# Prologue reshuffle: x loads and weight preparation on other queues, a third batch convolved ahead, projections moved in the early cycles, and a new order of the Winograd product steps

A Trainium2 kernel in Tile, reviewed for correctness before it was run.

## The reference

~~~python
import numpy as np
import jax
import jax.numpy as jnp
def _softmax(x, axis=-1):
    return jax.nn.softmax(x, axis=axis)
def _gelu(x):
    return jax.nn.gelu(x, approximate=True)
def _silu(x):
    return jax.nn.silu(x)
def _sigmoid(x):
    return jax.nn.sigmoid(x)
def _layernorm(x, axis=-1, eps=1e-5):
    m = jnp.mean(x, axis=axis, keepdims=True)
    v = jnp.var(x, axis=axis, keepdims=True)
    return (x - m) / jnp.sqrt(v + eps)
def _scatter_add(tgt, idx, src, axis=0):
    return tgt.at[idx].add(src)
def _segment_sum(src, seg, n):
    return jax.ops.segment_sum(src, seg, n)
kernel_name = 'mk_conv_seq_d2_conv_nchw1024_16bafa'
def setup_inputs(seed: int = 0):
    np.random.seed(seed)
    _w = jnp.asarray
    def _rec_inputs():
        import jax
        import jax.numpy as jnp
        _gk = jax.random.key(seed)
        x = -0.0003929 + 0.9999 * jax.random.normal(jax.random.fold_in(_gk, 1), (16, 1024, 32, 32), jnp.float32)
        return x
    x = _rec_inputs()
    def _L0_conv_setup():
        import jax, jax.numpy as jnp
        import numpy as np
        B, CIN, H, W = (16, 1024, 32, 32)
        WIDTH = 256
        OUT = 1024
        HEADS = WIDTH // 8
        KS = 3
        def unfold3x3(x):
            xp = jnp.pad(x, ((0, 0), (0, 0), (1, 1), (1, 1)))
            h, w = (x.shape[2], x.shape[3])
            patches = [xp[:, :, i:i + h, j:j + w] for i in range(KS) for j in range(KS)]
            return jnp.stack(patches, axis=2)
        def bn(x, s, b):
            return x * s[None, :, None, None] + b[None, :, None, None]
        def conv1x1(x, w):
            return jnp.einsum('bchw,oc->bohw', x, w)
        def self_att(x, wq, bnq_s, bnq_b, wk, bnk_s, bnk_b, wv, bnv_s, bnv_b, pos_h, pos_w, bnatt_s, bnatt_b):
            b, c, h, w = x.shape
            d = c // HEADS
            q = jax.nn.relu(bn(conv1x1(x, wq), bnq_s, bnq_b))
            k = jax.nn.relu(bn(conv1x1(x, wk), bnk_s, bnk_b))
            v = bn(conv1x1(x, wv), bnv_s, bnv_b)
            unfold_k = unfold3x3(k)
            pos = (pos_h + pos_w).reshape(1, c, KS * KS, 1, 1)
            kp = (unfold_k + pos).reshape(b, HEADS, d, KS * KS, h, w)
            qh = q.reshape(b, HEADS, d, h, w)
            attn = jnp.einsum('bgdhw,bgdkhw->bgkhw', qh, kp)
            attn = jax.nn.softmax(attn, axis=2)
            v_unf = unfold3x3(v).reshape(b, HEADS, d, KS * KS, h, w)
            out = jnp.einsum('bgdkhw,bgkhw->bgdhw', v_unf, attn).reshape(b, c, h, w)
            return jax.nn.relu(bn(out, bnatt_s, bnatt_b))
        key = jax.random.key(seed)
        ks = jax.random.split(key, 16)
        f = lambda k, shp, scale: jax.random.normal(k, shp, dtype=jnp.float32) * scale
        inp = {'x': f(ks[0], (B, CIN, H, W), 1.0), 'w_conv1': f(ks[1], (WIDTH, CIN), 1.0 / np.sqrt(CIN)), 'bn1_s': jnp.ones((WIDTH,), jnp.float32), 'bn1_b': jnp.zeros((WIDTH,), jnp.float32), 'wq': f(ks[2], (WIDTH, WIDTH), 1.0 / np.sqrt(WIDTH)), 'bnq_s': jnp.ones((WIDTH,), jnp.float32), 'bnq_b': jnp.zeros((WIDTH,), jnp.float32), 'wk': f(ks[3], (WIDTH, WIDTH), 1.0 / np.sqrt(WIDTH)), 'bnk_s': jnp.ones((WIDTH,), jnp.float32), 'bnk_b': jnp.zeros((WIDTH,), jnp.float32), 'wv': f(ks[4], (WIDTH, WIDTH), 1.0 / np.sqrt(WIDTH)), 'bnv_s': jnp.ones((WIDTH,), jnp.float32), 'bnv_b': jnp.zeros((WIDTH,), jnp.float32), 'pos_h': f(ks[5], (WIDTH, KS, 1), 1.0), 'pos_w': f(ks[6], (WIDTH, 1, KS), 1.0), 'bnatt_s': jnp.ones((WIDTH,), jnp.float32), 'bnatt_b': jnp.zeros((WIDTH,), jnp.float32), 'w_conv3': f(ks[7], (OUT, WIDTH), 1.0 / np.sqrt(WIDTH)), 'bn3_s': jnp.ones((OUT,), jnp.float32), 'bn3_b': jnp.zeros((OUT,), jnp.float32)}
        return inp
    _L0_conv_all = _L0_conv_setup()
    _L0_conv_in = {k: v for k, v in _L0_conv_all.items() if k in ('w_conv1', 'bn1_s', 'bn1_b', 'wq', 'bnq_s', 'bnq_b', 'wk', 'bnk_s', 'bnk_b', 'wv', 'bnv_s', 'bnv_b', 'pos_h', 'pos_w', 'bnatt_s', 'bnatt_b', 'w_conv3', 'bn3_s', 'bn3_b', )}
    del _L0_conv_all
    def _L1_conv_setup():
        import jax, jax.numpy as jnp
        import numpy as np
        EPS = 1e-05
        def _conv(x, w, stride=1, padding=0):
            return jax.lax.conv_general_dilated(x, w, window_strides=(stride, stride), padding=((padding, padding), (padding, padding)), dimension_numbers=('NCHW', 'OIHW', 'NCHW'))
        def _bn(x, gamma, beta, mean, var):
            inv = gamma / jnp.sqrt(var + EPS)
            return x * inv[None, :, None, None] + (beta - mean * inv)[None, :, None, None]
        key = jax.random.key(seed)
        ks = jax.random.split(key, 16)
        B, Cin, H, W = (64, 1024, 28, 28)
        width, Cout = (256, 1024)
        d = {}
        d['x'] = jax.random.normal(ks[0], (B, Cin, H, W), jnp.float32)
        d['w1'] = jax.random.normal(ks[1], (width, Cin, 1, 1), jnp.float32) * 0.03
        d['w2'] = jax.random.normal(ks[2], (width, width, 3, 3), jnp.float32) * 0.02
        d['w3'] = jax.random.normal(ks[3], (Cout, width, 1, 1), jnp.float32) * 0.03
        for i, c in [(1, width), (2, width), (3, Cout)]:
            d[f'g{i}'] = jnp.ones((c,), jnp.float32)
            d[f'b{i}'] = jnp.zeros((c,), jnp.float32)
            d[f'm{i}'] = jax.random.normal(ks[4 + i], (c,), jnp.float32) * 0.1
            d[f'v{i}'] = jax.random.uniform(ks[8 + i], (c,), jnp.float32, 0.5, 1.5)
        return d
    _L1_conv_all = _L1_conv_setup()
    _L1_conv_in = {k: v for k, v in _L1_conv_all.items() if k in ('w1', 'w2', 'w3', 'g1', 'b1', 'm1', 'v1', 'g2', 'b2', 'm2', 'v2', 'g3', 'b3', 'm3', 'v3', )}
    del _L1_conv_all
    return {
        "x": x,
        "L0_conv_w_conv1": _L0_conv_in["w_conv1"],
        "L0_conv_bn1_s": _L0_conv_in["bn1_s"],
        "L0_conv_bn1_b": _L0_conv_in["bn1_b"],
        "L0_conv_wq": _L0_conv_in["wq"],
        "L0_conv_bnq_s": _L0_conv_in["bnq_s"],
        "L0_conv_bnq_b": _L0_conv_in["bnq_b"],
        "L0_conv_wk": _L0_conv_in["wk"],
        "L0_conv_bnk_s": _L0_conv_in["bnk_s"],
        "L0_conv_bnk_b": _L0_conv_in["bnk_b"],
        "L0_conv_wv": _L0_conv_in["wv"],
        "L0_conv_bnv_s": _L0_conv_in["bnv_s"],
        "L0_conv_bnv_b": _L0_conv_in["bnv_b"],
        "L0_conv_pos_h": _L0_conv_in["pos_h"],
        "L0_conv_pos_w": _L0_conv_in["pos_w"],
        "L0_conv_bnatt_s": _L0_conv_in["bnatt_s"],
        "L0_conv_bnatt_b": _L0_conv_in["bnatt_b"],
        "L0_conv_w_conv3": _L0_conv_in["w_conv3"],
        "L0_conv_bn3_s": _L0_conv_in["bn3_s"],
        "L0_conv_bn3_b": _L0_conv_in["bn3_b"],
        "L1_conv_w1": _L1_conv_in["w1"],
        "L1_conv_w2": _L1_conv_in["w2"],
        "L1_conv_w3": _L1_conv_in["w3"],
        "L1_conv_g1": _L1_conv_in["g1"],
        "L1_conv_b1": _L1_conv_in["b1"],
        "L1_conv_m1": _L1_conv_in["m1"],
        "L1_conv_v1": _L1_conv_in["v1"],
        "L1_conv_g2": _L1_conv_in["g2"],
        "L1_conv_b2": _L1_conv_in["b2"],
        "L1_conv_m2": _L1_conv_in["m2"],
        "L1_conv_v2": _L1_conv_in["v2"],
        "L1_conv_g3": _L1_conv_in["g3"],
        "L1_conv_b3": _L1_conv_in["b3"],
        "L1_conv_m3": _L1_conv_in["m3"],
        "L1_conv_v3": _L1_conv_in["v3"],
    }
def reference(x, L0_conv_w_conv1, L0_conv_bn1_s, L0_conv_bn1_b, L0_conv_wq, L0_conv_bnq_s, L0_conv_bnq_b, L0_conv_wk, L0_conv_bnk_s, L0_conv_bnk_b, L0_conv_wv, L0_conv_bnv_s, L0_conv_bnv_b, L0_conv_pos_h, L0_conv_pos_w, L0_conv_bnatt_s, L0_conv_bnatt_b, L0_conv_w_conv3, L0_conv_bn3_s, L0_conv_bn3_b, L1_conv_w1, L1_conv_w2, L1_conv_w3, L1_conv_g1, L1_conv_b1, L1_conv_m1, L1_conv_v1, L1_conv_g2, L1_conv_b2, L1_conv_m2, L1_conv_v2, L1_conv_g3, L1_conv_b3, L1_conv_m3, L1_conv_v3):
    import jax
    import jax.numpy as jnp
    def _L0_conv_ref(x, w_conv1, bn1_s, bn1_b, wq, bnq_s, bnq_b, wk, bnk_s, bnk_b, wv, bnv_s, bnv_b, pos_h, pos_w, bnatt_s, bnatt_b, w_conv3, bn3_s, bn3_b):
        import jax, jax.numpy as jnp
        import numpy as np
        B, CIN, H, W = (16, 1024, 32, 32)
        WIDTH = 256
        OUT = 1024
        HEADS = WIDTH // 8
        KS = 3
        def unfold3x3(x):
            xp = jnp.pad(x, ((0, 0), (0, 0), (1, 1), (1, 1)))
            h, w = (x.shape[2], x.shape[3])
            patches = [xp[:, :, i:i + h, j:j + w] for i in range(KS) for j in range(KS)]
            return jnp.stack(patches, axis=2)
        def bn(x, s, b):
            return x * s[None, :, None, None] + b[None, :, None, None]
        def conv1x1(x, w):
            return jnp.einsum('bchw,oc->bohw', x, w)
        def self_att(x, wq, bnq_s, bnq_b, wk, bnk_s, bnk_b, wv, bnv_s, bnv_b, pos_h, pos_w, bnatt_s, bnatt_b):
            b, c, h, w = x.shape
            d = c // HEADS
            q = jax.nn.relu(bn(conv1x1(x, wq), bnq_s, bnq_b))
            k = jax.nn.relu(bn(conv1x1(x, wk), bnk_s, bnk_b))
            v = bn(conv1x1(x, wv), bnv_s, bnv_b)
            unfold_k = unfold3x3(k)
            pos = (pos_h + pos_w).reshape(1, c, KS * KS, 1, 1)
            kp = (unfold_k + pos).reshape(b, HEADS, d, KS * KS, h, w)
            qh = q.reshape(b, HEADS, d, h, w)
            attn = jnp.einsum('bgdhw,bgdkhw->bgkhw', qh, kp)
            attn = jax.nn.softmax(attn, axis=2)
            v_unf = unfold3x3(v).reshape(b, HEADS, d, KS * KS, h, w)
            out = jnp.einsum('bgdkhw,bgkhw->bgdhw', v_unf, attn).reshape(b, c, h, w)
            return jax.nn.relu(bn(out, bnatt_s, bnatt_b))
        residual = x
        h = jax.nn.relu(bn(conv1x1(x, w_conv1), bn1_s, bn1_b))
        h = self_att(h, wq, bnq_s, bnq_b, wk, bnk_s, bnk_b, wv, bnv_s, bnv_b, pos_h, pos_w, bnatt_s, bnatt_b)
        h = bn(conv1x1(h, w_conv3), bn3_s, bn3_b)
        return jax.nn.relu(h + residual)
    def _L1_conv_ref(x, w1, w2, w3, g1, b1, m1, v1, g2, b2, m2, v2, g3, b3, m3, v3):
        import jax, jax.numpy as jnp
        import numpy as np
        EPS = 1e-05
        def _conv(x, w, stride=1, padding=0):
            return jax.lax.conv_general_dilated(x, w, window_strides=(stride, stride), padding=((padding, padding), (padding, padding)), dimension_numbers=('NCHW', 'OIHW', 'NCHW'))
        def _bn(x, gamma, beta, mean, var):
            inv = gamma / jnp.sqrt(var + EPS)
            return x * inv[None, :, None, None] + (beta - mean * inv)[None, :, None, None]
        out = jax.nn.relu(_bn(_conv(x, w1), g1, b1, m1, v1))
        out = jax.nn.relu(_bn(_conv(out, w2, stride=1, padding=1), g2, b2, m2, v2))
        out = _bn(_conv(out, w3), g3, b3, m3, v3)
        return jax.nn.relu(out + x)
    def _gn(v, G=32, eps=1e-5):
        B_, C_, H_, W_ = v.shape
        g = v.reshape(B_, G, C_ // G, H_, W_)
        m = jnp.mean(g, axis=(2, 3, 4), keepdims=True)
        s = jnp.var(g, axis=(2, 3, 4), keepdims=True)
        return ((g - m) / jnp.sqrt(s + eps)).reshape(v.shape)
    def _ln_c(v, eps=1e-6):
        m = jnp.mean(v, axis=1, keepdims=True)
        s = jnp.var(v, axis=1, keepdims=True)
        return (v - m) / jnp.sqrt(s + eps)
    def _ln_t(v, eps=1e-5):
        m = jnp.mean(v, axis=-1, keepdims=True)
        s = jnp.var(v, axis=-1, keepdims=True)
        return (v - m) / jnp.sqrt(s + eps)
    def _to_tokens(v):
        B_, C_, H_, W_ = v.shape
        return v.reshape(B_, C_, H_ * W_).transpose(0, 2, 1)
    def _from_tokens(t, like):
        B_, C_, H_, W_ = like.shape
        return t.transpose(0, 2, 1).reshape(B_, C_, H_, W_)
    x = _L0_conv_ref(x, L0_conv_w_conv1, L0_conv_bn1_s, L0_conv_bn1_b, L0_conv_wq, L0_conv_bnq_s, L0_conv_bnq_b, L0_conv_wk, L0_conv_bnk_s, L0_conv_bnk_b, L0_conv_wv, L0_conv_bnv_s, L0_conv_bnv_b, L0_conv_pos_h, L0_conv_pos_w, L0_conv_bnatt_s, L0_conv_bnatt_b, L0_conv_w_conv3, L0_conv_bn3_s, L0_conv_bn3_b)
    x = _L1_conv_ref(x, L1_conv_w1, L1_conv_w2, L1_conv_w3, L1_conv_g1, L1_conv_b1, L1_conv_m1, L1_conv_v1, L1_conv_g2, L1_conv_b2, L1_conv_m2, L1_conv_v2, L1_conv_g3, L1_conv_b3, L1_conv_m3, L1_conv_v3)
    return x
~~~

## The kernel before

This version passed the check below.

~~~python
from contextlib import ExitStack
import concourse.bass as bass
import concourse.tile as tile
from concourse import mybir
from concourse._compat import with_exitstack
from concourse.ap import AP
F32 = mybir.dt.float32
AF = mybir.ActivationFunctionType
ALU = mybir.AluOpType
AX = mybir.AxisListType
P = 128
B, C, H, W = 16, 1024, 32, 32
HW = H * W
WID = 256
NC = C // P
NW = WID // P
HALF = HW // 2
HROWS = H // 2
KK = 9
HEAD_DIM = 8
EPS = 1e-5
RELU = AF.Relu
XSTREAM = 4
NJ = 4
JROWS = H // NJ
JPIX = JROWS * W
PW = W + 2
HALO = (JROWS + 2) * PW
NPOS = 4
G = P // HEAD_DIM
NH = NW * G
NU = 4
NT = H // 2
TILES = NT * NT
_PARAMS = [
    ("L0_conv_bn1_s", NW), ("L0_conv_bn1_b", NW),
    ("L0_conv_bnq_s", NW), ("L0_conv_bnq_b", NW),
    ("L0_conv_bnk_s", NW), ("L0_conv_bnk_b", NW),
    ("L0_conv_bnv_s", NW), ("L0_conv_bnv_b", NW),
    ("L0_conv_bnatt_s", NW), ("L0_conv_bnatt_b", NW),
    ("L0_conv_bn3_s", NC), ("L0_conv_bn3_b", NC),
    ("L1_conv_g1", NW), ("L1_conv_g2", NW), ("L1_conv_g3", NC),
    ("L1_conv_b1", NW), ("L1_conv_b2", NW), ("L1_conv_b3", NC),
    ("L1_conv_m1", NW), ("L1_conv_m2", NW), ("L1_conv_m3", NC),
    ("L1_conv_v1", NW), ("L1_conv_v2", NW), ("L1_conv_v3", NC),
    ("L0_conv_pos_h", 3 * NW), ("L0_conv_pos_w", 3 * NW),
]
_COL = {}
_NPAR = 0
for _n, _k in _PARAMS:
    _COL[_n] = _NPAR
    _NPAR += _k
_NBN = NW + NW + NC
@with_exitstack
def sa_bottleneck_kernel(ctx: ExitStack, tc: tile.TileContext, x, w1t, wqkvt, w3t, u1t, u2t, u3t, params, out):
    nc = tc.nc
    ctx.enter_context(tc.manual_schedule())
    const = ctx.enter_context(tc.tile_pool(name="const", bufs=1))
    wpool = ctx.enter_context(tc.tile_pool(name="wpool", bufs=3))
    xpool = ctx.enter_context(tc.tile_pool(name="xpool", bufs=XSTREAM))
    rpool = ctx.enter_context(tc.tile_pool(name="rpool", bufs=NC))
    hpool = ctx.enter_context(tc.tile_pool(name="hpool", bufs=3))
    apool = ctx.enter_context(tc.tile_pool(name="apool", bufs=1))
    ppool = ctx.enter_context(tc.tile_pool(name="ppool", bufs=4))
    zpool = ctx.enter_context(tc.tile_pool(name="zpool", bufs=1))
    psum = ctx.enter_context(tc.tile_pool(name="psum", bufs=4, space=bass.MemoryType.PSUM))
    dram = ctx.enter_context(tc.tile_pool(name="dram", bufs=1, space=bass.MemoryType.DRAM))
    xs, xr = {}, {}
    def load_x(b, c):
        if b < B:
            t = xpool.tile([P, HW], F32, tag="x", name=f"x_{b}_{c}")
            nc.gpsimd.dma_start(t, x[b, c * P : (c + 1) * P, :])
            xs[b, c] = t
    def load_residual(b, c):
        if b < B:
            t = rpool.tile([P, HW], F32, tag="r", name=f"r_{b}_{c}")
            nc.gpsimd.dma_start(t, x[b, c * P : (c + 1) * P, :])
            xr[b, c] = t
    par = const.tile([P, _NPAR], F32, tag="par", name="par")
    nc.scalar.dma_start(par, params)
    uw = dram.tile([NU, P, NW, NU, WID], F32, tag="uw", name="uw")
    ws = dram.tile([2, P, NW, C], F32, tag="ws", name="ws")
    queue, ready = [], []
    def fetch(name, b):
        t = wpool.tile([P, 2048], F32, tag="w", name=f"{name}_{b}")
        if name[0] == "U":
            i = int(name[1])
            nc.sync.dma_start(t, uw[i].rearrange("p m j o -> p (m j o)"))
            ready.append((name, b, t.rearrange("p (m j o) -> p m j o", m=NW, j=NU)))
            return
        if name in ("w3", "u3"):
            nc.sync.dma_start(t, ws[name == "u3"].rearrange("p n o -> p (n o)"))
            ready.append((name, b, t.rearrange("p (n o) -> p n o", n=NW)))
            return
        src, n = {"w1": (w1t, WID), "wqkv": (wqkvt, 3 * WID), "u1": (u1t, WID)}[name]
        chunks = src.shape[0] // P
        view = t[:, : chunks * n].rearrange("p (c n) -> p c n", n=n)
        nc.sync.dma_start(view, src.rearrange("(c p) n -> p c n", p=P))
        ready.append((name, b, view))
    def more_weights():
        if queue:
            fetch(*queue.pop(0))
    def take(name, b):
        at, of, t = ready.pop(0)
        assert (at, of) == (name, b), (at, of, name, b)
        return t
    def col(name, j, n=1):
        return par[:, _COL[name] + j : _COL[name] + j + n]
    def bn_block(name):
        return par[:, _COL[name] : _COL[name] + _NBN]
    bn_inv = const.tile([P, _NBN], F32, tag="bn_inv", name="bn_inv")
    bn_sh = const.tile([P, _NBN], F32, tag="bn_sh", name="bn_sh")
    bn_a = const.tile([P, _NBN], F32, tag="bn_a", name="bn_a")
    bn_r = const.tile([P, _NBN], F32, tag="bn_r", name="bn_r")
    bn_t = const.tile([P, _NBN], F32, tag="bn_t", name="bn_t")
    nc.vector.tensor_scalar(bn_a, bn_block("L1_conv_v1"), EPS, None, ALU.add)
    nc.scalar.activation(bn_r, bn_a, AF.Sqrt)
    nc.vector.reciprocal(bn_t, bn_r)
    nc.vector.tensor_mul(bn_t, bn_t, bn_a)
    nc.vector.tensor_add(bn_t, bn_t, bn_r)
    nc.vector.tensor_scalar(bn_t, bn_t, 0.5, None, ALU.mult)
    nc.vector.reciprocal(bn_r, bn_t)
    nc.vector.tensor_mul(bn_inv, bn_r, bn_block("L1_conv_g1"))
    nc.vector.tensor_mul(bn_t, bn_inv, bn_block("L1_conv_m1"))
    nc.vector.tensor_sub(bn_sh, bn_block("L1_conv_b1"), bn_t)
    members = const.tile([P, G], F32, tag="members", name="members")
    nc.gpsimd.memset(members, 1.0)
    for base, sign in ((0, 1), (HEAD_DIM - 1, -1)):
        nc.gpsimd.affine_select(
            out=members,
            in_=members,
            compare_op=ALU.is_ge,
            fill=0.0,
            base=base,
            pattern=[[-sign * HEAD_DIM, G]],
            channel_multiplier=sign,
        )
    offsets = const.tile([P, NW, NPOS], F32, tag="offsets", name="offsets")
    pos = const.tile([P, NW, G, NPOS], F32, tag="pos", name="pos")
    for n in range(NW):
        for half, name in enumerate(("L0_conv_pos_h", "L0_conv_pos_w")):
            nc.vector.tensor_tensor(
                offsets[:, n, 2 * half : 2 * half + 2],
                col(name, 3 * n, 2),
                col(name, 3 * n + 2).to_broadcast([P, 2]),
                ALU.subtract,
            )
        nc.vector.tensor_tensor(
            pos[:, n],
            members.unsqueeze(2).to_broadcast([P, G, NPOS]),
            offsets[:, n].unsqueeze(1).to_broadcast([P, G, NPOS]),
            ALU.mult,
        )
    ones = const.tile([P, P], F32, tag="ones", name="ones")
    nc.gpsimd.memset(ones, 1.0)
    eye = const.tile([P, P], F32, tag="eye", name="eye")
    nc.gpsimd.affine_select(
        out=eye, in_=ones, compare_op=ALU.is_equal, fill=0.0, base=0, pattern=[[-1, P]], channel_multiplier=1
    )
    def scaled_weights(which, src, scale):
        t = ppool.tile([P, NW, C], F32, tag="t", name="scaled")
        nc.scalar.dma_start(t, src.rearrange("(n p) o -> p n o", p=P))
        diag = ppool.tile([P, 2 * HW], F32, tag="t", name="diag")[:, :C]
        nc.vector.tensor_tensor(
            diag.rearrange("p (o m) -> p o m", m=P),
            eye.unsqueeze(1).to_broadcast([P, NC, P]),
            scale.unsqueeze(2).to_broadcast([P, NC, P]),
            ALU.mult,
        )
        row = psum.tile([P, C], F32, tag="ps", name="row")
        for half in range(2):
            nc.tensor.matmul(row[:, halves(half)], ones, diag[:, halves(half)], start=True, stop=True)
        for n in range(NW):
            nc.vector.tensor_tensor(t[:, n, :], t[:, n, :], row, ALU.mult)
        nc.scalar.dma_start(ws[which], t)
    def spread(g, dst, shape):
        s = rpool.tile([P, HW], F32, tag="r", name="s")[:, :shape]
        t = rpool.tile([P, HW], F32, tag="r", name="t")[:, :shape]
        nc.vector.tensor_add(s, g(0), g(2))
        nc.vector.tensor_scalar(t, g(1), 0.5, None, ALU.mult)
        nc.vector.scalar_tensor_tensor(dst(1), s, 0.5, t, ALU.mult, ALU.add)
        nc.vector.scalar_tensor_tensor(dst(2), s, 0.5, t, ALU.mult, ALU.subtract)
    def winograd_weights():
        for m in range(NW):
            g = []
            for i in range(3):
                t = rpool.tile([P, HW], F32, tag="r", name="g")[:, : 3 * WID]
                nc.scalar.dma_start(t, u2t[m * P : (m + 1) * P, i * 3 * WID : (i + 1) * 3 * WID])
                g.append(t)
            mid = [rpool.tile([P, HW], F32, tag="r", name="mid")[:, : 3 * WID] for _ in range(2)]
            spread(lambda i: g[i], lambda i: mid[i - 1], 3 * WID)
            for i, row in enumerate((g[0], mid[0], mid[1], g[2])):
                u = ppool.tile([P, 2 * HW], F32, tag="t", name="u")[:, : NU * WID]
                u = u.rearrange("p (j o) -> p j o", j=NU)
                row = row.rearrange("p (j o) -> p j o", j=3)
                spread(lambda j: row[:, j, :], lambda j: u[:, j, :], WID)
                nc.scalar.activation(u[:, 0, :], row[:, 0, :], AF.Identity)
                nc.scalar.activation(u[:, 3, :], row[:, 2, :], AF.Identity)
                nc.scalar.dma_start(uw[i][:, m], u)
            yield
    pads = []
    for name in ("kp", "vh"):
        t = const.tile([P, NW, H + 2, PW], F32, tag=name, name=name)
        nc.gpsimd.memset(t, 0.0)
        pads.append(t)
    kp, vh = pads
    def inside(t, n):
        return t[:, n, 1 : 1 + H, 1 : 1 + W]
    def rows(ap):
        return ap.rearrange("p (r w) -> p r w", w=W)
    def halves(half):
        return slice(half * HALF, (half + 1) * HALF)
    def reduce_conv(chunk, wt, evict):
        ps = [psum.tile([P, HW], F32, tag="ps", name="ps") for _ in range(NW)]
        for c in range(NC):
            src = chunk(c)
            for n in range(NW):
                for half in range(2):
                    nc.tensor.matmul(
                        ps[n][:, halves(half)],
                        wt[:, c, n * P : (n + 1) * P],
                        src[:, halves(half)],
                        start=(c == 0),
                        stop=(c == NC - 1),
                    )
            if c == NC - 1:
                for n in range(NW):
                    evict(n, ps[n])
                more_weights()
            yield c
    class Expand:
        def __init__(self, b, shift):
            self.b, self.shift, self.ahead = b, shift, []
        def seed(self):
            ps = psum.tile([P, HW], F32, tag="ps", name="ps")
            nc.scalar.activation(ps, xr[self.b, len(self.ahead)], AF.Identity)
            self.ahead.append(ps)
        def chunks(self, wt, src, then):
            for o in range(NC):
                ps = self.ahead[o]
                for half in range(2):
                    for n in range(NW):
                        nc.tensor.matmul(
                            ps[:, halves(half)],
                            wt[:, n, o * P : (o + 1) * P],
                            src[:, n, halves(half)],
                            start=False,
                            stop=(n == NW - 1),
                            skip_group_check=True,
                        )
                (self.seed if o + 2 < NC else then)()
                nc.scalar.activation(xr[self.b, o], ps, RELU, bias=self.shift(o), scale=1.0)
                if o == NC - 1:
                    more_weights()
                yield o
    def nothing():
        pass
    def first_conv(b):
        w1 = take("w1", b)
        h = hpool.tile([P, NW, HW], F32, tag="h", name=f"h_{b}")
        def evict(n, ps):
            nc.scalar.activation(
                h[:, n, :], ps, RELU, bias=col("L0_conv_bn1_b", n), scale=col("L0_conv_bn1_s", n)
            )
        hidden[b] = h
        for c in reduce_conv(lambda c: xs.pop((b, c)), w1, evict):
            c += XSTREAM
            load_x(b + c // NC, c % NC)
            yield c - XSTREAM
    hidden, projected, attended = {}, {}, {}
    def by_quarter(name, width, per):
        t = dram.tile([NJ, NW, P * per // HEAD_DIM, width], F32, tag=name, name=name)
        return t.rearrange("j n c w -> n c j w"), t.rearrange("j n (g d) w -> (j n g) (d w)", d=per)
    def project(b):
        wqkv = take("wqkv", b)
        h = hidden.pop(b)
        def conv(which, n):
            ps = psum.tile([P, HW], F32, tag="ps", name="ps")
            at = which * WID + n * P
            for half in range(2):
                for m in range(NW):
                    nc.tensor.matmul(
                        ps[:, halves(half)],
                        wqkv[:, m, at : at + P],
                        h[:, m, halves(half)],
                        start=(m == 0),
                        stop=(m == NW - 1),
                    )
            return ps
        def norm(dst, src, name, n, func):
            nc.scalar.activation(
                dst, src, func,
                bias=col(f"L0_conv_{name}_b", n), scale=col(f"L0_conv_{name}_s", n),
            )
        def halo(name, which, func, pad):
            t = apool.tile([P, HEAD_DIM, HALO], F32, tag=name, name=f"{name}_{b}")
            moved[name] = t.rearrange("p d (r w) -> p d r w", w=PW)
            room, back = by_quarter(name, HALO, HEAD_DIM)
            for n in range(NW):
                norm(inside(pad, n), rows(conv(which, n)), name, n, func)
                block = pad[:, n]
                nc.sync.dma_start(
                    room[n], AP(block.tensor, block.offset, [block.ap[0], [JROWS * PW, NJ], [1, HALO]])
                )
                if n == NW - 1:
                    nc.gpsimd.dma_start(t.rearrange("p d w -> p (d w)"), back)
                yield name, n
        moved = projected[b] = {}
        yield from halo("bnk", 1, RELU, kp)
        q = ppool.tile([P, NW, HW], F32, tag="t", name=f"q_{b}")
        moved["q"] = apool.tile([P, HEAD_DIM, JPIX], F32, tag="qc", name=f"qc_{b}")
        room, back = by_quarter("q", JPIX, HEAD_DIM)
        for n in range(NW):
            norm(q[:, n, :], conv(0, n), "bnq", n, RELU)
            nc.sync.dma_start(room[n], q[:, n, :].rearrange("p (j w) -> p j w", j=NJ))
            if n == NW - 1:
                nc.gpsimd.dma_start(moved["q"].rearrange("p d w -> p (d w)"), back)
            yield "q", n
        for at in halo("bnv", 2, AF.Identity, vh):
            if at[1] == 0:
                ps = psum.tile([P, HW], F32, tag="ps", name="ps")
                for half in range(2):
                    for n in range(NW):
                        nc.tensor.matmul(
                            ps[n * G * NPOS : (n + 1) * G * NPOS, halves(half)],
                            pos[:, n].rearrange("p g t -> p (g t)"),
                            q[:, n, halves(half)],
                            start=True,
                            stop=True,
                        )
                by_offset = ppool.tile([P, 2 * HW], F32, tag="t", name="by_offset")[:, :HW]
                nc.scalar.activation(by_offset, ps, AF.Identity)
                pc = apool.tile([P, NPOS, JPIX], F32, tag="pc", name=f"pc_{b}")
                room, back = by_quarter("pos", JPIX, NPOS)
                by_offset = by_offset.rearrange("p (j w) -> p j w", j=NJ)
                for n in range(NW):
                    nc.sync.dma_start(room[n], by_offset[n * G * NPOS : (n + 1) * G * NPOS])
                nc.gpsimd.dma_start(pc.rearrange("p t w -> p (t w)"), back)
                moved["pos"] = pc
            else:
                more_weights()
            yield at
    def by_row(t):
        return t.rearrange("p d (r w) -> p d r w", w=W)
    def logits(b):
        qc, kc, pc = (projected[b][name] for name in ("q", "bnk", "pos"))
        e = apool.tile([P, KK, JPIX], F32, tag="e", name=f"e_{b}")
        for k in range(KK):
            i, j = divmod(k, 3)
            t = ppool.tile([P, HEAD_DIM, JPIX], F32, tag="t", name="prod")
            nc.vector.tensor_tensor(
                by_row(t), by_row(qc), kc[:, :, i : i + JROWS, j : j + W], ALU.mult
            )
            nc.vector.tensor_add(t[:, 0:4], t[:, 0:4], t[:, 4:8])
            nc.vector.tensor_add(t[:, 0:2], t[:, 0:2], t[:, 2:4])
            nc.vector.tensor_add(e[:, k, :], t[:, 0], t[:, 1])
            yield 4.6
        by_tap = e.rearrange("p (i j) n -> p i j n", i=3)
        shape = [P, 2, 3, JPIX]
        part = by_tap[:, 0:2]
        nc.vector.tensor_tensor(part, part, pc[:, 0:2].unsqueeze(2).to_broadcast(shape), ALU.add)
        shape = [P, 3, 2, JPIX]
        part = by_tap[:, :, 0:2]
        nc.vector.tensor_tensor(part, part, pc[:, 2:4].unsqueeze(1).to_broadcast(shape), ALU.add)
        yield 3.5
        def tree(op, dst):
            t = ppool.tile([P, 2 * HW], F32, tag="t", name="tree")[:, :HW]
            t = t.rearrange("p (k n) -> p k n", k=4)
            nc.vector.tensor_tensor(t, e[:, 0:4, :], e[:, 4:8, :], op)
            nc.vector.tensor_tensor(t[:, 0:2, :], t[:, 0:2, :], t[:, 2:4, :], op)
            nc.vector.tensor_tensor(dst, t[:, 0, :], t[:, 1, :], op)
            nc.vector.tensor_tensor(dst, dst, e[:, 8, :], op)
        mx = apool.tile([P, JPIX], F32, tag="mx", name="mx")
        tree(ALU.max, mx)
        yield 2.7
        nc.vector.tensor_tensor(e, e, mx.unsqueeze(1).to_broadcast([P, KK, JPIX]), ALU.subtract)
        yield 2.6
        yield 2.5
        nc.scalar.activation(e, e, AF.Exp)
        yield 3.0
        se = apool.tile([P, JPIX], F32, tag="se", name="se")
        tree(ALU.add, se)
        nc.vector.reciprocal(se, se)
        yield 3.9
        weights_of[b] = e, se
    weights_of = {}
    def weighted(b):
        e, se = weights_of.pop(b)
        vc = projected.pop(b)["bnv"]
        acc = ppool.tile([P, HEAD_DIM, JPIX], F32, tag="t", name="acc")
        def term(k, dst):
            i, j = divmod(k, 3)
            nc.vector.tensor_tensor(
                by_row(dst),
                rows(e[:, k, :]).unsqueeze(1).to_broadcast([P, HEAD_DIM, JROWS, W]),
                vc[:, :, i : i + JROWS, j : j + W],
                ALU.mult,
            )
        term(0, acc)
        yield 2.3
        for k in range(1, KK):
            t = ppool.tile([P, HEAD_DIM, JPIX], F32, tag="t", name="term")
            term(k, t)
            nc.vector.tensor_add(acc, acc, t)
            yield 4.6
        nc.vector.tensor_mul(acc, acc, se.unsqueeze(1).to_broadcast([P, HEAD_DIM, JPIX]))
        a = hpool.tile([P, NW, HW], F32, tag="h", name=f"a_{b}")
        room, back = by_quarter("a", JPIX, HEAD_DIM)
        nc.sync.dma_start(back, acc.rearrange("p d w -> p (d w)"))
        for n in range(NW):
            nc.gpsimd.dma_start(a[:, n, :].rearrange("p (j w) -> p j w", j=NJ), room[n])
        attended[b] = a
        yield 2.3
    def finish_attended(b):
        for n in range(NW):
            nc.scalar.activation(
                attended[b][:, n, :], attended[b][:, n, :], RELU,
                bias=col("L0_conv_bnatt_b", n), scale=col("L0_conv_bnatt_s", n),
            )
    def attend(b):
        yield from logits(b)
        yield from weighted(b)
    def last_conv(b):
        return Expand(b, lambda o: col("L0_conv_bn3_b", o))
    def reduce_one(b):
        def evict(n, ps):
            nc.scalar.activation(
                inside(vh, n), rows(ps), RELU, bias=bn_sh[:, n : n + 1], scale=bn_inv[:, n : n + 1]
            )
        yield from reduce_conv(lambda c: xr[b, c], take("u1", b), evict)
    def transform(b):
        SIGNS = ((0, 2, ALU.subtract), (1, 2, ALU.add), (2, 1, ALU.subtract), (1, 3, ALU.subtract))
        for i0, i1, op in SIGNS:
            t = zpool.tile([P, NW, NT, PW], F32, tag="tv", name="tv")
            nc.vector.tensor_tensor(
                t, vh[:, :, i0 : i0 + 2 * NT - 1 : 2, :], vh[:, :, i1 : i1 + 2 * NT - 1 : 2, :], op
            )
            v = ppool.tile([P, NU, NW, TILES], F32, tag="t", name="v")
            for j, (j0, j1, opj) in enumerate(SIGNS):
                nc.vector.tensor_tensor(
                    v[:, j].rearrange("p n (r w) -> p n r w", w=NT),
                    t[:, :, :, j0 : j0 + 2 * NT - 1 : 2],
                    t[:, :, :, j1 : j1 + 2 * NT - 1 : 2],
                    opj,
                )
            yield v
    def winograd_conv(b, forms, early):
        h2 = hpool.tile([P, NW, HW], F32, tag="h", name=f"h2_{b}")
        hidden_one[b] = h2
        image = h2.rearrange("p n (r two w) -> p two (n r) w", two=2, w=W)
        even, odd = ([image[:, parity, :, at::2] for at in range(2)] for parity in range(2))
        us, sums, firsts, diffs = {}, {}, {}, {}
        def small(name, bufs=2):
            return zpool.tile([P, NW * TILES], F32, tag=name, name=name, bufs=bufs)
        def by_tile(ap):
            return ap.rearrange("p (r w) -> p r w", w=NT)
        def products(i, j, at, start):
            if i not in us:
                us[i] = take(f"U{i}", b), early.pop(0)
                sums[i] = psum.tile([P, 2, NW * TILES], F32, tag="ps", name="ps")
            u, v = us[i]
            for n in range(NW):
                for m in range(NW):
                    nc.tensor.matmul(
                        sums[i][:, at, n * TILES : (n + 1) * TILES],
                        u[:, m, j, n * P : (n + 1) * P],
                        v[:, j, m, :],
                        start=(start and m == 0 and n == 0),
                        stop=(m == NW - 1),
                        skip_group_check=True,
                    )
        def first(i):
            products(i, 1, 0, True)
            firsts[i] = small("m1")
            nc.scalar.activation(firsts[i], sums[i][:, 0], AF.Identity)
        def third(i):
            products(i, 3, 1, True)
        def second(i):
            products(i, 2, 0, False)
            both = small("m12")
            nc.scalar.activation(both, sums[i][:, 0], AF.Identity)
            diffs[i] = small("d", 1)
            nc.vector.scalar_tensor_tensor(diffs[i], firsts[i], 2.0, both, ALU.mult, ALU.subtract)
        def last(i):
            products(i, 0, 0, False)
            more_weights()
            one, three = (by_tile(sums[i][:, at]) for at in range(2))
            two = by_tile(diffs[i])
            if i < 2:
                to = (even, odd)[i]
                nc.vector.tensor_tensor(to[1], two, three, ALU.subtract)
                nc.scalar.activation(to[0], one, AF.Identity)
                if i == 1:
                    for at in range(2):
                        nc.vector.tensor_tensor(even[at], even[at], odd[at], ALU.add)
            else:
                nc.vector.tensor_tensor(two, two, three, ALU.subtract)
                for at, z in enumerate((one, two)):
                    if i == 2:
                        nc.vector.tensor_tensor(even[at], even[at], z, ALU.add)
                    nc.vector.tensor_tensor(odd[at], odd[at], z, ALU.subtract)
            if i == 0:
                early.append(next(forms))
        early.append(next(forms))
        for part, i in (
            (first, 0), (third, 0), (first, 1), (second, 0), (third, 1), (last, 0), (second, 1),
            (first, 2), (third, 2), (last, 1), (second, 2), (first, 3), (last, 2), (second, 3),
            (third, 3), (last, 3),
        ):
            part(i)
            yield part, i
    hidden_one = {}
    def finish_winograd(b):
        h2 = hidden_one[b]
        for n in range(NW):
            nc.scalar.activation(
                h2[:, n, :], h2[:, n, :], RELU,
                bias=bn_sh[:, NW + n : NW + n + 1], scale=bn_inv[:, NW + n : NW + n + 1],
            )
    def expand_last(b):
        return Expand(b, lambda o: bn_sh[:, 2 * NW + o : 2 * NW + o + 1])
    class Side:
        def __init__(self):
            self.parts, self.owed = None, 0.0
        def start(self, parts):
            self.finish()
            self.parts, self.owed = parts, 0.0
        def leave(self, us):
            if self.parts is None:
                return
            self.owed += us
            while self.owed > 0:
                cost = next(self.parts, None)
                if cost is None:
                    self.parts = None
                    return
                self.owed -= cost
        def finish(self):
            self.leave(1e9)
    side = Side()
    def along(main, us):
        for _ in main:
            side.leave(us)
    BEHIND = 3
    def cycle(b, conv3):
        for o in conv3.chunks(take("w3", b), attended.pop(b), nothing):
            if o < BEHIND and b > 0:
                load_residual(b, NC - BEHIND + o)
            side.leave(3.0)
        along(reduce_one(b), 3.0)
        forms = transform(b)
        early = []
        if 0 < b and b + 2 < B:
            for c in first_conv(b + 2):
                if c in (0, 3):
                    early.append(next(forms))
                else:
                    side.leave(3.0)
        else:
            early += [next(forms), next(forms)]
        last = expand_last(b)
        more = b + 2 < B
        for at, _ in enumerate(winograd_conv(b, forms, early)):
            if not more and at in (12, 14):
                last.seed()
        if more:
            for at in project(b + 2):
                if at == ("bnk", 0):
                    finish_winograd(b)
                elif at == ("q", 1):
                    side.finish()
                    last.seed()
                elif at == ("bnv", 0):
                    last.seed()
                side.leave(3.0)
            side.start(attend(b + 2))
        else:
            side.finish()
            finish_winograd(b)
        following = last_conv(b + 1) if b + 1 < B else None
        for o in last.chunks(
            take("u3", b), hidden_one.pop(b), following.seed if following else nothing
        ):
            nc.scalar.dma_start(out[b, o * P : (o + 1) * P, :], xr.pop((b, o)))
            if o >= BEHIND:
                load_residual(b + 1, o - BEHIND)
            if o == 4 and following:
                finish_attended(b + 1)
            side.leave(3.0)
        return following
    queue += [("w1", 0), ("wqkv", 0), ("w1", 1), ("w1", 2), ("wqkv", 1)]
    for b in range(B):
        queue += [("w3", b), ("u1", b)]
        if 0 < b and b + 2 < B:
            queue.append(("w1", b + 2))
        queue += [(f"U{i}", b) for i in range(NU)]
        if b + 2 < B:
            queue.append(("wqkv", b + 2))
        queue.append(("u3", b))
    load_x(0, 0)
    more_weights()
    for c in range(1, XSTREAM):
        load_x(0, c)
    more_weights()
    more_weights()
    forms = winograd_weights()
    for c in first_conv(0):
        if c in (2, 4):
            next(forms)
    scaled_weights(0, w3t, col("L0_conv_bn3_s", 0, NC))
    scaled_weights(1, u3t, bn_inv[:, 2 * NW : 2 * NW + NC])
    along(project(0), 0.0)
    for c in range(NC):
        load_residual(0, c)
    side.start(attend(0))
    along(first_conv(1), 3.4)
    along(first_conv(2), 3.4)
    conv3 = last_conv(0)
    for at in project(1):
        if at == ("q", 1):
            side.finish()
            conv3.seed()
        elif at == ("bnv", 0):
            conv3.seed()
        side.leave(3.4)
    finish_attended(0)
    side.start(attend(1))
    for b in range(B):
        conv3 = cycle(b, conv3)
def kernel(**inputs):
    import numpy as _np
    import concourse.bacc as _bacc
    import concourse.tile as _tile
    from concourse import mybir as _mybir
    from concourse.bass_utils import run_bass_kernel_spmd as _run
    a = {name: _np.asarray(v) for name, v in inputs.items()}
    def columns(v):
        v = v.reshape(-1, P, v.size // v.shape[0])
        return v.transpose(1, 0, 2).reshape(P, -1)
    layout = {
        "x": a["x"].reshape(B, C, HW),
        "w1t": a["L0_conv_w_conv1"].T,
        "wqkvt": _np.concatenate([a[f"L0_conv_w{n}"].T for n in "qkv"], axis=1),
        "w3t": a["L0_conv_w_conv3"].T,
        "u1t": a["L1_conv_w1"].reshape(WID, C).T,
        "u2t": a["L1_conv_w2"].transpose(1, 2, 3, 0).reshape(WID, KK * WID),
        "u3t": a["L1_conv_w3"].reshape(C, WID).T,
        "params": _np.concatenate([columns(a[name]) for name, _ in _PARAMS], axis=1),
    }
    nc = _bacc.Bacc("TRN2", target_bir_lowering=False, num_devices=1)
    arrays, args = {}, []
    for name, v in layout.items():
        v = _np.ascontiguousarray(v)
        arrays[f"in_{name}_dram"] = v
        args.append(
            nc.dram_tensor(f"in_{name}_dram", v.shape, _mybir.dt.from_np(v.dtype), kind="ExternalInput").ap()
        )
    args.append(nc.dram_tensor("out_0_dram", (B, C, HW), _mybir.dt.float32, kind="ExternalOutput").ap())
    with _tile.TileContext(nc) as tc:
        sa_bottleneck_kernel(tc, *args)
    r = _run(nc, [arrays], core_ids=[0])
    return r.results[0]["out_0_dram"].reshape(B, C, H, W)
~~~

## The change

The change aims to shorten the start of the kernel and keep the tensor engine busier. Early x loads go to the scalar queue, the first weight arrives in chunks, and scaled and Winograd weights are prepared through the sync queue and VectorE before the first convolution. Batch 3's first convolution moves into the prologue, so in the first two cycles the projections run after the last expansion. The Winograd steps are reordered so that each row's independent `third` product comes first and gives the evictions more time.

~~~diff
--- before.py
+++ after.py
@@ -20,8 +20,9 @@
 HEAD_DIM = 8
 EPS = 1e-5
 RELU = AF.Relu
 XSTREAM = 4
+AHEAD = 4
 NJ = 4
 JROWS = H // NJ
 JPIX = JROWS * W
 PW = W + 2
@@ -68,9 +69,9 @@
     xs, xr = {}, {}
     def load_x(b, c):
         if b < B:
             t = xpool.tile([P, HW], F32, tag="x", name=f"x_{b}_{c}")
-            nc.gpsimd.dma_start(t, x[b, c * P : (c + 1) * P, :])
+            (nc.scalar if b < AHEAD else nc.gpsimd).dma_start(t, x[b, c * P : (c + 1) * P, :])
             xs[b, c] = t
     def load_residual(b, c):
         if b < B:
             t = rpool.tile([P, HW], F32, tag="r", name=f"r_{b}_{c}")
@@ -94,9 +95,14 @@
             return
         src, n = {"w1": (w1t, WID), "wqkv": (wqkvt, 3 * WID), "u1": (u1t, WID)}[name]
         chunks = src.shape[0] // P
         view = t[:, : chunks * n].rearrange("p (c n) -> p c n", n=n)
-        nc.sync.dma_start(view, src.rearrange("(c p) n -> p c n", p=P))
+        src = src.rearrange("(c p) n -> p c n", p=P)
+        if b == 0 and name == "w1":
+            for c in range(chunks):
+                nc.sync.dma_start(view[:, c], src[:, c])
+        else:
+            nc.sync.dma_start(view, src)
         ready.append((name, b, view))
     def more_weights():
         if queue:
             fetch(*queue.pop(0))
@@ -156,11 +162,9 @@
     eye = const.tile([P, P], F32, tag="eye", name="eye")
     nc.gpsimd.affine_select(
         out=eye, in_=ones, compare_op=ALU.is_equal, fill=0.0, base=0, pattern=[[-1, P]], channel_multiplier=1
     )
-    def scaled_weights(which, src, scale):
-        t = ppool.tile([P, NW, C], F32, tag="t", name="scaled")
-        nc.scalar.dma_start(t, src.rearrange("(n p) o -> p n o", p=P))
+    def scale_row(scale):
         diag = ppool.tile([P, 2 * HW], F32, tag="t", name="diag")[:, :C]
         nc.vector.tensor_tensor(
             diag.rearrange("p (o m) -> p o m", m=P),
             eye.unsqueeze(1).to_broadcast([P, NC, P]),
@@ -169,11 +173,15 @@
         )
         row = psum.tile([P, C], F32, tag="ps", name="row")
         for half in range(2):
             nc.tensor.matmul(row[:, halves(half)], ones, diag[:, halves(half)], start=True, stop=True)
+        return row
+    def scaled_weights(which, src, row):
+        t = ppool.tile([P, NW, C], F32, tag="t", name="scaled")
+        nc.sync.dma_start(t, src.rearrange("(n p) o -> p n o", p=P))
         for n in range(NW):
             nc.vector.tensor_tensor(t[:, n, :], t[:, n, :], row, ALU.mult)
-        nc.scalar.dma_start(ws[which], t)
+        nc.sync.dma_start(ws[which], t)
     def spread(g, dst, shape):
         s = rpool.tile([P, HW], F32, tag="r", name="s")[:, :shape]
         t = rpool.tile([P, HW], F32, tag="r", name="t")[:, :shape]
         nc.vector.tensor_add(s, g(0), g(2))
@@ -184,20 +192,20 @@
         for m in range(NW):
             g = []
             for i in range(3):
                 t = rpool.tile([P, HW], F32, tag="r", name="g")[:, : 3 * WID]
-                nc.scalar.dma_start(t, u2t[m * P : (m + 1) * P, i * 3 * WID : (i + 1) * 3 * WID])
+                nc.sync.dma_start(t, u2t[m * P : (m + 1) * P, i * 3 * WID : (i + 1) * 3 * WID])
                 g.append(t)
             mid = [rpool.tile([P, HW], F32, tag="r", name="mid")[:, : 3 * WID] for _ in range(2)]
             spread(lambda i: g[i], lambda i: mid[i - 1], 3 * WID)
             for i, row in enumerate((g[0], mid[0], mid[1], g[2])):
                 u = ppool.tile([P, 2 * HW], F32, tag="t", name="u")[:, : NU * WID]
                 u = u.rearrange("p (j o) -> p j o", j=NU)
                 row = row.rearrange("p (j o) -> p j o", j=3)
                 spread(lambda j: row[:, j, :], lambda j: u[:, j, :], WID)
-                nc.scalar.activation(u[:, 0, :], row[:, 0, :], AF.Identity)
-                nc.scalar.activation(u[:, 3, :], row[:, 2, :], AF.Identity)
-                nc.scalar.dma_start(uw[i][:, m], u)
+                nc.vector.tensor_copy(u[:, 0, :], row[:, 0, :])
+                nc.vector.tensor_copy(u[:, 3, :], row[:, 2, :])
+                nc.sync.dma_start(uw[i][:, m], u)
             yield
     pads = []
     for name in ("kp", "vh"):
         t = const.tile([P, NW, H + 2, PW], F32, tag=name, name=name)
@@ -502,11 +510,11 @@
             if i == 0:
                 early.append(next(forms))
         early.append(next(forms))
         for part, i in (
-            (first, 0), (third, 0), (first, 1), (second, 0), (third, 1), (last, 0), (second, 1),
-            (first, 2), (third, 2), (last, 1), (second, 2), (first, 3), (last, 2), (second, 3),
-            (third, 3), (last, 3),
+            (third, 0), (first, 0), (third, 1), (second, 0), (first, 1), (last, 0), (second, 1),
+            (third, 2), (first, 2), (last, 1), (third, 3), (first, 3), (second, 2), (second, 3),
+            (last, 2), (last, 3),
         ):
             part(i)
             yield part, i
     hidden_one = {}
@@ -540,90 +548,97 @@
     side = Side()
     def along(main, us):
         for _ in main:
             side.leave(us)
-    BEHIND = 3
+    BEHIND = 1
     def cycle(b, conv3):
         for o in conv3.chunks(take("w3", b), attended.pop(b), nothing):
             if o < BEHIND and b > 0:
                 load_residual(b, NC - BEHIND + o)
             side.leave(3.0)
         along(reduce_one(b), 3.0)
         forms = transform(b)
         early = []
-        if 0 < b and b + 2 < B:
+        if has_first(b):
             for c in first_conv(b + 2):
                 if c in (0, 3):
                     early.append(next(forms))
                 else:
                     side.leave(3.0)
         else:
             early += [next(forms), next(forms)]
         last = expand_last(b)
-        more = b + 2 < B
+        more, late = b + 2 < B, b + 2 < AHEAD
         for at, _ in enumerate(winograd_conv(b, forms, early)):
-            if not more and at in (12, 14):
+            if (late or not more) and at in (12, 14):
                 last.seed()
-        if more:
+        def projections():
             for at in project(b + 2):
-                if at == ("bnk", 0):
+                if at == ("bnk", 0) and not late:
                     finish_winograd(b)
                 elif at == ("q", 1):
                     side.finish()
-                    last.seed()
-                elif at == ("bnv", 0):
+                    if not late:
+                        last.seed()
+                elif at == ("bnv", 0) and not late:
                     last.seed()
                 side.leave(3.0)
             side.start(attend(b + 2))
+        if more and not late:
+            projections()
         else:
-            side.finish()
             finish_winograd(b)
         following = last_conv(b + 1) if b + 1 < B else None
         for o in last.chunks(
             take("u3", b), hidden_one.pop(b), following.seed if following else nothing
         ):
             nc.scalar.dma_start(out[b, o * P : (o + 1) * P, :], xr.pop((b, o)))
             if o >= BEHIND:
                 load_residual(b + 1, o - BEHIND)
-            if o == 4 and following:
+            if o == 4 and following and not late:
+                side.finish() if not more else None
                 finish_attended(b + 1)
             side.leave(3.0)
+        if late:
+            projections()
+            finish_attended(b + 1)
         return following
-    queue += [("w1", 0), ("wqkv", 0), ("w1", 1), ("w1", 2), ("wqkv", 1)]
+    def has_first(b):
+        return AHEAD <= b + 2 < B
+    queue += [("w1", 0), ("wqkv", 0), ("w1", 1), ("w1", 2), ("wqkv", 1), ("w1", 3)]
     for b in range(B):
         queue += [("w3", b), ("u1", b)]
-        if 0 < b and b + 2 < B:
+        if has_first(b):
             queue.append(("w1", b + 2))
         queue += [(f"U{i}", b) for i in range(NU)]
+        after = [("u3", b)]
         if b + 2 < B:
-            queue.append(("wqkv", b + 2))
-        queue.append(("u3", b))
+            after.insert(1 if b + 2 < AHEAD else 0, ("wqkv", b + 2))
+        queue += after
     load_x(0, 0)
     more_weights()
     for c in range(1, XSTREAM):
         load_x(0, c)
     more_weights()
     more_weights()
-    forms = winograd_weights()
-    for c in first_conv(0):
-        if c in (2, 4):
-            next(forms)
-    scaled_weights(0, w3t, col("L0_conv_bn3_s", 0, NC))
-    scaled_weights(1, u3t, bn_inv[:, 2 * NW : 2 * NW + NC])
+    scales = [scale_row(col("L0_conv_bn3_s", 0, NC)), scale_row(bn_inv[:, 2 * NW : 2 * NW + NC])]
+    scaled_weights(0, w3t, scales[0])
+    scaled_weights(1, u3t, scales[1])
+    for _ in winograd_weights():
+        pass
+    along(first_conv(0), 0.0)
     along(project(0), 0.0)
     for c in range(NC):
         load_residual(0, c)
     side.start(attend(0))
     along(first_conv(1), 3.4)
     along(first_conv(2), 3.4)
+    along(project(1), 3.4)
+    along(first_conv(3), 3.4)
+    side.finish()
     conv3 = last_conv(0)
-    for at in project(1):
-        if at == ("q", 1):
-            side.finish()
-            conv3.seed()
-        elif at == ("bnv", 0):
-            conv3.seed()
-        side.leave(3.4)
+    for _ in range(2):
+        conv3.seed()
     finish_attended(0)
     side.start(attend(1))
     for b in range(B):
         conv3 = cycle(b, conv3)
~~~

## The check

The check is the build for the chip, then a run in the instruction-level simulator with its race detector on. The run must end, and the outputs must be finite and agree with the reference within bounds. The ways it can end:

A. it passes
B. a data race: two accesses to the same memory (SBUF, PSUM or DRAM) that nothing orders, a PSUM bank conflict among them
C. a semaphore race: a wait that different increments can meet, or an increment or clear that is not ordered with a wait and can change what the wait sees
D. deadlock or hang: instructions wait on each other for ever, whether the build finds the cycle, the simulator stops, or the run times out
E. NaN or inf turns up in an output or on the way
F. wrong values: finite, but they differ from the reference by more than the check allows
G. a read of memory that was never written or still holds another tile's data, or an access out of bounds
H. the build refuses the kernel: no space, an operand or instruction that the hardware rules do not allow, or a check of the builder such as low-precision accumulation
I. the chip stops the program with an error

## The review, before the run

**Winograd temporaries (least trust).** The new tail of the step list is `(third, 3), (first, 3), (second, 2), (second, 3), (last, 2), (last, 3)`. `second(i)` creates `diffs[i] = small("d", 1)` and writes it with `nc.vector.scalar_tensor_tensor(diffs[i], ...)`. `last(i)` reads it through `two = by_tile(diffs[i])`, again on VectorE.

Tag "d" has one slot. Life spans in the new order:
- d0 is written at step 3 and last read at step 5.
- d1 is written at step 6 and last read at step 9.
- d2 is written at step 12 and last read at step 14.
- d3 is written at step 13.

So d3's first write needs the slot of d2, and d2 is free only after the VectorE reads in `last(2)`, one step later on the same engine. The old list ran `(second, 2), (first, 3), (last, 2), (second, 3)`, so one slot was enough.

The kernel enters `tc.manual_schedule()`, and its hand interleaving through `side.leave` makes sense only if each engine keeps code order. VectorE would then wait at d3 for an instruction behind it in its own queue. This arises first in batch 0. Only a scheduler free to pull `last(2)` ahead of d3 would escape.

A second slot is not trivial either. The pools come to about 211.7 KB per partition against about 208 KiB usable, and another "d" costs 2,048 bytes.

**m1, m12 and tv.** m1 has two slots. m1_2 and m1_3 are live together, and m1_1 ended at `second(1)`. This is safe. m12 and tv are transient.

**PSUM in the product steps.** `at` 0 and 1 are separate 2 KiB banks. In each bank only the first matmul starts the group, so the n=1 columns find clear bits and overwrite. This matches the zero-region rule on the Trainium skill's PSUM page. For every i, `first` precedes `second`, which precedes `last`. Two sums plus two seeds fill the four "ps" slots at most.

**bnv in the prologue.** `along(project(1), 3.4)` no longer calls `side.finish()` at `("q", 1)`. About 76 of the 101 units of `attend(0)` are emitted when the gpsimd DMA into bnv_1 is issued, so later `term` reads of bnv_0 follow it in code. Tag "bnv" has one slot. The DMA must wait for VectorE, but those terms need nothing from the gpsimd queue, so with per-engine order this is no cycle. A strictly global order would block here too. bnk, qc and pc are last read by about 45 units, before they are rewritten.

**hpool, three slots.** The prologue ends with h_2, h_3 and a_0. In cycle 0, a_0 is freed before h2_0 is written. a_1 comes at `side.finish()` inside `projections()`, after h2_0 is released. Three suffice.

**ppool, four slots.** `acc` plus v0 to v2 makes four. v3 is written after `products(0, 0, 0, False)`, the last use of v0. This is safe.

**Weights.** The order of `take` matches the queue: w1_0, wqkv_0, w1_1, w1_2, wqkv_1, w1_3, w3_0. The early cycles have u3 before wqkv, as `after.insert(1, ...)` does. U3 is fetched at `last(0)`, before `third(3)`. Three slots hold.

**Residuals with BEHIND = 1.** Tiles 0 to 6 are loaded after each output store, and tile 7 in the next cycle at o = 0. The seeds at o = 6 and 7 need tiles 0 and 1, which are loaded by then.

**Late cycles.** Two seeds for the following batch leave two "ps" slots for `project`, enough for one convolution at a time. `attended[b+1]` exists before `finish_attended(b + 1)`.

**x loads on the scalar queue.** A load waits for the matmuls of the chunk four earlier. Of ScalarE's work, those need only what is placed earlier on ScalarE.

**Prologue weights.** `uw` and `ws` are written before the fetches that read them. The chunked `view[:, c]` covers all of w1. VectorE copies replace identity activations with equal values. Numerics are unchanged, and no uninitialised read was found.

Chances: A 0.18, B 0.02, C 0.01, D 0.70, E 0.01, F 0.02, G 0.03, H 0.03, I 0.00.
Forecast: D.

## The result

The version deadlocked.

~~~text
DeadlockException: Deadlock detected!
Tile r_1_0_1055 (needed by I-1056, InstDMACopy from kernel.py::78) is waiting for a slot of tag 'r' of pool 'rpool' (bufs=8); all of that tag's slots are held by r_0_0_395, r_0_1_397, r_0_2_399, r_0_3_401, r_0_4_403, r_0_5_405, r_0_6_407, r_0_7_409.
Tile d_1013 (needed by I-1014, InstTensorScalarPtr from kernel.py::491) is waiting for a slot of tag 'd' (without tag= or offset=, a tile's tag is its name) of pool 'zpool' (bufs=1); all of that tag's slots are held by d_1003.
Tile u1_1_1130 (needed by I-1131, InstDMACopy from kernel.py::104) is waiting for a slot of tag 'w' of pool 'wpool' (bufs=3); all of that tag's slots are held by u3_0_980, w3_1_1032, wqkv_2_1019.
If the tiles on a line above must be live at the same time, raise bufs= for their tag or give some of them another tag.
  line 674, in kernel: with _tile.TileContext(nc) as tc:
~~~

## The repair

A later version passed the same check. Against the failing version:

~~~diff
--- before.py
+++ after.py
@@ -386,7 +386,7 @@
         yield 2.5
         nc.scalar.activation(e, e, AF.Exp)
         yield 3.0
-        se = apool.tile([P, JPIX], F32, tag="se", name="se")
+        se = apool.tile([P, JPIX], F32, tag="mx", name="se")
         tree(ALU.add, se)
         nc.vector.reciprocal(se, se)
         yield 3.9
@@ -458,8 +458,8 @@
         image = h2.rearrange("p n (r two w) -> p two (n r) w", two=2, w=W)
         even, odd = ([image[:, parity, :, at::2] for at in range(2)] for parity in range(2))
         us, sums, firsts, diffs = {}, {}, {}, {}
-        def small(name, bufs=2):
-            return zpool.tile([P, NW * TILES], F32, tag=name, name=name, bufs=bufs)
+        def small(name):
+            return zpool.tile([P, NW * TILES], F32, tag=name, name=name, bufs=2)
         def by_tile(ap):
             return ap.rearrange("p (r w) -> p r w", w=NT)
         def products(i, j, at, start):
@@ -487,7 +487,7 @@
             products(i, 2, 0, False)
             both = small("m12")
             nc.scalar.activation(both, sums[i][:, 0], AF.Identity)
-            diffs[i] = small("d", 1)
+            diffs[i] = small("d")
             nc.vector.scalar_tensor_tensor(diffs[i], firsts[i], 2.0, both, ALU.mult, ALU.subtract)
         def last(i):
             products(i, 0, 0, False)
~~~

## Which parts matter

Each of these was run through the same check:

- only the part of the repair at lines 389 to 389 (from `se = apool.tile([P, JPIX], F32, tag="se", name="se")`) of the failing version: deadlocked, as before
- only the part of the repair at lines 490 to 490 (from `diffs[i] = small("d", 1)`) of the failing version: was refused by the build ("ValueError: Not enough space for pool "zpool" with 16.25 kb per partition, max_allocated=0 in MemoryType.SB. There was 15.25 kb per partition left /   Pool allocated at kernel.py:66 /   line 675, in kernel: sa_bottleneck_kernel(tc, *args)")
- the repair without its part at lines 389 to 389 (from `se = apool.tile([P, JPIX], F32, tag="se", name="se")`) of the failing version: was refused by the build ("ValueError: Not enough space for pool "zpool" with 16.25 kb per partition, max_allocated=0 in MemoryType.SB. There was 15.25 kb per partition left /   Pool allocated at kernel.py:66 /   line 675, in kernel: sa_bottleneck_kernel(tc, *args)")
- the repair without its part at lines 461 to 462 (from `def small(name, bufs=2):`) of the failing version: passed the check

## Why

The cause is the new tail of the step list in `winograd_conv` together with `diffs[i] = small("d", 1)`, which gives tag "d" one slot.

The list now ends `(second, 2), (second, 3), (last, 2), (last, 3)`. Each `second(i)` takes a "d" tile and writes it on VectorE. Each `last(i)` reads that tile through `two = by_tile(diffs[i])`, also on VectorE. In code order:

1. `second(2)` writes its "d" tile.
2. `second(3)` writes the next "d" tile.
3. `last(2)` makes the final reads of the first tile.

The holder is therefore the tile of `second(2)`, and the waiter is the write in `second(3)`. The slot comes free only after `last(2)`, which stands behind the waiting write on the same engine. Under `tc.manual_schedule()` nothing moves it forward, so VectorE waits for its own later work. The old list ran `(second, 2), (first, 3), (last, 2), (second, 3)`, and one slot was enough.

The trip can be counted. Three calls of `more_weights` open the prologue, and six convolutions and projections each make one more, the last fetching `U0` of batch 0. In cycle 0 the `w3` expansion fetches `U1`, and `reduce_one` fetches `U2`. Then `last(0)` fetches `U3`, `last(1)` fetches `u3`, `last(2)` fetches `wqkv` of batch 2, and `last(3)` fetches `w3` of batch 1. Tiles d_1003 and d_1013 are numbered between u3_0_980 and wqkv_2_1019, so they lie between `last(1)` and `last(2)` of batch 0. The only two `second` calls there are `second(2)` and `second(3)`.

The other two lines of the message follow from this one:

- **`r_1_0_1055`.** It is loaded at o = 1 of the last expansion, after the store of r_0_0 in code. That store needs an expansion that reads `h2`. `h2` needs `last(2)` and `last(3)`.
- **`u1_1_1130`.** It is fetched at the end of the same expansion. u3_0 is held for that expansion's matmuls. w3_1 and wqkv_2 are for work later still.

The repair's active line is `diffs[i] = small("d")`, which gives "d" two slots. The write in `second(3)` then takes the slot that the tile of `second(2)` does not hold; the tile from `second(1)` no longer needs one, since its last reader, `last(1)`, is three steps before `second(2)`. This is a cure: the two tiles that must live together each get memory.

That line alone is refused for space. The pool holds tv 4,352 bytes, m1 and m12 4,096 each, and d 2,048, which is 14.25 kb. A second "d" makes 16.25 kb, and the tool reports 15.25 kb left. The line `se = apool.tile([P, JPIX], F32, tag="mx", name="se")` removes a separate 1,024-byte slot, which is the missing 1 kb. Sharing fits because on VectorE the last read of `mx`, the subtraction from `e`, precedes the first write of `se`, and the last read of `se`, the final multiply into `acc`, precedes the next batch's first write of `mx`.

The runs of parts agree. The `se` line alone still deadlocks, and the repair without it is refused. The repair without the rewrite of `def small` passes, because `small("d")` already picks up the default of two, so that edit is tidying.

Putting `(last, 2)` before `(second, 3)` again should also break the cycle without extra memory (not run). The evidence does not show whether it would keep the speed sought by the change. The rest of the change stayed in place in the version that passed, so it is not part of the fault.

## On a chip

The build stops, so this program never reaches a chip. The page "PSUM — Partial Sum Buffer" of the Trainium skill calls VectorE's queue strict FIFO, so the same instruction order with the same wait would hang there. If the write went ahead without the wait, the code shows that it would overwrite a tile `last(2)` has yet to read; neither case was run.

## The review in hindsight

The review named the fault, the tag, the two steps and the letter. The deciding step was to write the life span of each "d" tile against the new list: "d2 is written at step 12 and last read at step 14" and "d3 is written at step 13". It then noted that the release stands on the same engine behind the waiting write, and took from `tc.manual_schedule()` and the hand interleaving that each engine keeps code order, so that nothing would pull it ahead. It placed the failure in batch 0, which the fetch count confirms.

Its remark that a second slot is "not trivial either" was borne out by the build's refusal of that line alone.

The paragraph on `bnv` left a condition open: "A strictly global order would block here too." No `bnv` tile is in the message, and the passing version keeps that prologue, so this doubt is closed. There is no real flaw in the argument that decided the forecast.

## What to carry to other kernels

When hand-ordered steps are permuted, list the first write and last read of every temporary against the new order and compare the overlap with the tag's `bufs`. A tag with one slot deadlocks when a second tile's first write stands before the first tile's last read on the same in-order engine. Before adding a slot, add up all the pools in bytes: here one more 2,048-byte slot fitted only after two tiles with disjoint lives shared a tag. In a message with several waiting tiles, look for the line whose holder is freed only by work behind the waiter on its own engine, and test whether the other lines follow from it.
